# A change to a kernel

A Trainium2 kernel in raw Bass for eight cores. Each change is traced through the code before it is run; then its result is given, and at the end why.

## The inputs

The reference program's inputs, by name, type and shape, before any split over the cores:

~~~text
L0_attn_x: float32 [2, 2048, 256]
L0_attn_wq: float32 [256, 256]
L0_attn_bq: float32 [256]
L0_attn_wu: float32 [256, 256]
L0_attn_bu: float32 [256]
L0_ffn_ln_gamma: float32 [256]
L0_ffn_ln_beta: float32 [256]
L0_ffn_fc1_q: int32 [256, 1024]
L0_ffn_fc1_scales: float32 [2, 1024]
L0_ffn_fc1_bias: float32 [1024]
L0_ffn_fc2_q: int32 [1024, 256]
L0_ffn_fc2_scales: float32 [8, 256]
L0_ffn_fc2_bias: float32 [256]
~~~

## The kernel

This version passes the check below. Parts that the changes do not touch are left out, as marked.

~~~python
from contextlib import ExitStack
import numpy as np
import concourse.bass as bass
import concourse.mybir as mybir
F32 = mybir.dt.float32
F32R = mybir.dt.float32r
I32 = mybir.dt.int32
ALU = mybir.AluOpType
ACT = mybir.ActivationFunctionType
AX = mybir.AxisListType
NCORES = 8
P = 128
EMB = 256
HD = 16
CH = EMB // HD
ROWS = 512
GROUPS = ROWS // P
EH = EMB // P
PLACES = CH // EH
F = 1024
FC = F // P
EPS = 1e-5
SCALE = float(EMB) ** -0.5
# ... lines 24 to 27 left out
QT = 512
QS = P * CH // QT
VW = 32
K_ROWS = 4 * HD
COPIES = P // K_ROWS
LATER = GROUPS - 1
# ... lines 34 to 75 stand in the diff
        return nc.dram_tensor(name, shape, dt, kind=kind).ap()
    n_columns = 5 * EH + FC + FC * EH + EH * FC
    x_rows = dram("x_rows", [GROUPS, P, EMB])
    x_cols = dram("x_cols", [EH, P, ROWS])
    wq_t = dram("wq_t", [P, EH, EMB])
    wu_t = dram("wu_t", [P, EH, EMB])
    fc1_q = dram("fc1_q", [P, EH * F], I32)
    fc2_q = dram("fc2_q", [P, FC * EMB], I32)
    columns = dram("columns", [P, n_columns])
    bq_row = dram("bq_row", [1, EMB])
    out_cols = dram("out_cols", [EH, P, ROWS], kind="ExternalOutput")
    with ExitStack() as ctx:
        def sb(name, shape, dt=F32):
            return ctx.enter_context(nc.sbuf_tensor(name, shape, dt))
        def sem(name):
            return ctx.enter_context(nc.semaphore(name))
        with ExitStack() as early:
# ... lines 93 to 106 stand in the diff
        keys = sb("keys", [P, GROUPS, CH, P], F32R)
        queries = sb("queries", [P, GROUPS, PLACES, P], F32R)
        values = sb("values", [P, GROUPS, CH, VW])
        x_in = sb("x_in", [P, GROUPS, EMB])
        xT = sb("xT", [P, EH, ROWS])
        xn = sb("xn", [P, GROUPS, EMB])
        hn = sb("hn", [P, GROUPS, EMB])
        xnT = sb("xnT", [P, EH, ROWS])
# ... lines 115 to 117 left out
        wq_sb = sb("wq_sb", [P, EH, EMB])
        wu_sb = sb("wu_sb", [P, EH, EMB])
        w1_hi = sb("w1_hi", [P, EH * F], F32R)
        w2_hi = sb("w2_hi", [P, FC * EMB], F32R)
        cols = sb("cols", [P, n_columns])
# ... lines 123 to 128 stand in the diff
        b2_half = sb("b2_half", [P, EH])
        s2_quarter = sb("s2_quarter", [P, EH, FC])
        ident = sb("ident", [P, P])
# ... lines 132 to 139 left out
        length2 = sb("length2", [P, GROUPS, CH])
# ... lines 141 to 145 left out
        excess_top = sb("excess_top", [P, 1])
        excess_all = sb("excess_all", [1, 1])
        wide = sb("wide", [1, 1], I32)
# ... lines 149 to 168 left out
        bq_c, bu_c, gamma_c, beta_c, b2_c = (column(EH) for _ in range(5))
# ... lines 170 to 172 left out
        scores_ps = ctx.enter_context(nc.psum_tensor("scores", [P, SCORE_SLOTS * 2 * QT], F32))
        accs_ps = ctx.enter_context(nc.psum_tensor("accs", [P, 2 * QT], F32))
        score_ps = [scores_ps[:, i * 2 * QT:(i + 1) * 2 * QT] for i in range(SCORE_SLOTS)]
        acc_ps = [accs_ps[:, 0:QT], accs_ps[:, QT:2 * QT]]
        bank = [scores_ps[:, i * QT:(i + 1) * QT] for i in range(2 * SCORE_SLOTS)]
# ... lines 178 to 188 left out
        xn_ready = [sem("xn_first_ready"), sem("xn_rest_ready")]
        hn_ready = sem("hn_ready")
        x0_turned = sem("x0_turned")
        xnT_ready = [sem("xnT_first_ready"), sem("xnT_rest_ready")]
# ... lines 193 to 201 left out
        queries0_ready = sem("queries0_ready")
        keys0_ready = sem("keys0_ready")
        q_cols_ready = sem("q_cols_ready")
        q_hi_ready = sem("q_hi_ready")
        q_lo_ready = sem("q_lo_ready")
        stacked = [None] + [sem(f"stacked{g}") for g in range(1, GROUPS)]
        q_sq_ready = sem("q_sq_ready")
        values_ready = sem("values_ready")
        length2_ready = sem("length2_ready")
        own_top_ready = sem("own_top_ready")
        own_diag_ready = sem("own_diag_ready")
        tops_in_psum = sem("tops_in_psum")
        head_top_ready = sem("head_top_ready")
        shift_ready = sem("shift_ready")
# ... lines 216 to 222 left out
        side_in_psum = sem("side_in_psum")
        side_free = sem("side_free")
# ... lines 225 to 231 left out
        exp_u_ready = sem("exp_u_ready")
        gate_den_ready = sem("gate_den_ready")
# ... lines 234 to 239 stand in the diff
        pv_done = sem("pv_done")
        acc_turned = sem("acc_turned")
# ... lines 242 to 244 left out
        s_in_psum = sem("s_in_psum")
# ... lines 246 to 254 left out
        block = ctx.enter_context(nc.Block())
        PARTS = [slice(0, 1), slice(1, GROUPS)]
        def rows_of(g):
# ... lines 258 to 264 stand in the diff
            return again * GROUPS + g
        def shift_rows(g):
            return (y_hi if g < 2 else y_lo)[0:2, (g % 2) * FC // 2:(g % 2 + 1) * FC // 2, :]\
                .rearrange("r f n -> r (f n)").rearrange("r (c b n) -> r b c n", b=COPIES, n=P)
        STACKS = 2 * COPIES * 4
        def s_place(g, h):
# ... lines 271 to 277 stand in the diff
            sp.dma_start(wq_sb[:, :, :], wq_t).then_inc(wq_loaded, 16)
            sp.dma_start(bq_sb[:, :], bq_row).then_inc(bq_loaded, 16)
# ... lines 280 to 282 left out
            sp.dma_start(w1_int[:, :], fc1_q).then_inc(w_loaded[0], 16)
            sp.dma_start(w2_int[:, :], fc2_q).then_inc(w_loaded[1], 16)
            sp.dma_start(wu_sb[:, :, :], wu_t).then_inc(late_loaded, 16)
            sp.dma_start(xT[:, :, :], x_cols.rearrange("h p n -> p h n")).then_inc(late_loaded, 16)
            def stack(g, part, key_place, query_place):
                flat = part[:, g - 1, :, :].bitcast(F32)
                for copy in range(COPIES):
                    for place in key_place:
                        start = copy * K_ROWS + place * HD
                        sp.dma_start(keys[start:start + HD, g, :, :].bitcast(F32)
                                     .rearrange("d (c h) n -> d c (h n)", h=EH),
                                     flat.rearrange("p h n -> p (h n)")).then_inc(stacked[g], 16)
                    for place in query_place:
                        start = copy * K_ROWS + place * HD
                        sp.dma_start(queries[start:start + HD, g, :, :].bitcast(F32), flat[:, copy, :])\
                            .then_inc(stacked[g], 16)
# ... lines 299 to 407 left out
        def _(act):
# ... lines 409 to 411 left out
            act.activation(xnT[:, :, rows_of(0)], x0_ps.rearrange("p (h n) -> p h n", h=EH), ACT.Copy)\
                .then_inc(xnT_ready[0], 1)
            act.wait_ge(q0_hi_ready, 1)
            act.activation(key_rows[:, :, :, 0, :], q0_hi[:, :, :].bitcast(F32).unsqueeze(2)
                           .to_broadcast([P, CH, 2 * COPIES, HD]), ACT.Copy).then_inc(key_hi_spread, 1)
            act.wait_ge(q0_lo_ready, 1)
            act.activation(query_rows[:, :, 1, :, :], q0_lo[:, :, :].bitcast(F32).unsqueeze(2)
                           .to_broadcast([P, CH, 2, HD]), ACT.Copy).then_inc(query_lo_spread, 1)
            for i in range(2):
                act.wait_ge(query_bank_turned, i + 1)
                act.activation(queries[:, 0, i * 4:(i + 1) * 4, :].rearrange("p c n -> p (c n)"), query_bank[i], ACT.Copy)\
                    .then_inc(queries0_ready, 1)
            def tanh(again, f):
                n = again * FC + f
                act.wait_ge(side_free, side_count(again, FC1 + EH * f + EH - 1))
                if n >= 2:
                    act.wait_ge(y_ready, n - 1)
                act.activation(y_tanh[f % 2], y_pre[:, f % 3, :], ACT.Tanh, scale=0.5).then_inc(y_tanh_ready, 1)
# ... lines 430 to 452 stand in the diff
            with act.If(is_wide):
                for f in range(FC):
# ... lines 455 to 462 stand in the diff
                count = 0
                def link(ins):
# ... lines 465 to 467 left out
                each = range(groups.start, groups.stop)
# ... lines 469 to 504 left out
            def save_values(g, source):
                return dve.tensor_copy(values[:, g, :, 0:HD].rearrange("p (c h) d -> p h c d", h=EH),
                                       source.rearrange("p (h d c) -> p h c d", h=EH, d=HD))
            def lengths(g):
                dve.wait_ge(q_sq_ready, g + 1)
                dve.tensor_reduce(length2[:, g, :], q_sq[:, g, :].rearrange("p (c d) -> p c d", d=HD), AX.X, ALU.add)\
                    .then_inc(length2_ready, 1)
            def own_tops(first, last):
                dve.wait_ge(length2_ready, last)
                dve.tensor_reduce(own_top[:, first:last], length2[:, first:last, :], AX.X, ALU.max).then_inc(own_top_ready, 1)
                dve.wait_ge(own_top_ready, min(first, 1) + 1)
                for g in range(first, last):
                    dve.tensor_scalar(own_diag[:, max(g - 1, 0), :], ident[:, :], own_top[:, g:g + 1], None, ALU.mult)\
                        .then_inc(own_diag_ready, 1)
            def head_shifts(first, last, source):
                dve.tensor_reduce(head_top[:, first:last], source.rearrange("p (g n) -> p g n", n=P), AX.X, ALU.max)\
                    .then_inc(head_top_ready, 1)
                dve.wait_ge(head_top_ready, min(first, 1) + 1)
                dve.tensor_scalar(shift[:, first:last], head_top[:, first:last], -SCALE, None, ALU.mult)\
                    .then_inc(shift_ready, 1)
# ... lines 525 to 538 left out
            dve.tensor_copy(key_rows[:, :, :, 1, :], q0_lo[:, :, :].bitcast(F32).unsqueeze(2)
                            .to_broadcast([P, CH, 2 * COPIES, HD])).then_inc(key_lo_spread, 1)
# ... lines 541 to 543 left out
            def save_keys0(i):
                dve.wait_ge(key_bank_turned, i + 1)
                dve.tensor_copy(keys[:, 0, i * 4:(i + 1) * 4, :].rearrange("p c n -> p (c n)"), key_bank[i])\
                    .then_inc(keys0_ready, 1)
            save_keys0(0)
            dve.wait_ge(tops_in_psum, 1)
            head_shifts(0, 1, top0_ps)
            for i in range(1, 4):
                save_keys0(i)
            for _ in rest:
                pass
# ... lines 555 to 557 left out
                .then_inc(halves_ready, 1)
            for n in range(2):
# ... lines 560 to 566 stand in the diff
                dve.tensor_scalar(hT[:, h, :], bank_of(0, n), gamma_c[:, h:h + 1], beta_c[:, h:h + 1],
                                  ALU.mult, ALU.add).then_inc(side_free, 1)
            def fc1_sum(again, f, k):
                n, m = FC1 + EH * f + k, again * FC + f
                dve.wait_ge(side_in_psum, side_count(again, n))
                pre = y_pre[:, f % 3, :]
                if k == 0:
                    if m >= 3:
                        dve.wait_ge(y_ready, m - 2)
                    dve.tensor_scalar(pre, bank_of(again, n), s1_c[:, f, 0:1], b1_c[:, f:f + 1], ALU.mult, ALU.add)\
                        .then_inc(side_free, 1)
                else:
                    dve.wait_ge(side_free, side_count(again, n - 1))
                    dve.scalar_tensor_tensor(out=pre, in0=bank_of(again, n), scalar=s1_c[:, f, 1:2], in1=pre,
                                             op0=ALU.mult, op1=ALU.add).then_inc(side_free, 1)
            def hidden(again, f):
                m = again * FC + f
                dve.wait_ge(y_tanh_ready, m + 1)
                if m >= 2:
                    dve.wait_ge(y_lo_ready, m - 1)
                dve.scalar_tensor_tensor(out=y[f % 2], in0=y_tanh[f % 2], scalar=1.0, in1=y_pre[:, f % 3, :],
                                         op0=ALU.add, op1=ALU.mult).then_inc(y_ready, 1)
            def seed_u(again):
                dve.wait_ge(halves_ready, 2)
                dve.wait_ge(xnT_ready[0], 1)
                dve.wait_ge(xnT_ready[1], EH)
                for h in range(EH):
                    dve.tensor_scalar(u[:, h, :], xnT[:, h, :], b2_half[:, h:h + 1], None, ALU.add).then_inc(u_seeded, 1)
            def add_z(again, h, f):
                n = FC2 + FC * h + f
                dve.wait_ge(side_in_psum, side_count(again, n))
                if f == 0:
                    dve.wait_ge(u_seeded, EH * (again + 1))
                else:
                    dve.wait_ge(side_free, side_count(again, n - 1))
                dve.scalar_tensor_tensor(out=u[:, h, :], in0=bank_of(again, n), scalar=s2_quarter[:, h, f:f + 1],
                                         in1=u[:, h, :], op0=ALU.mult, op1=ALU.add).then_inc(side_free, 1)
            def clamp_u(again, h):
                dve.wait_ge(side_free, side_count(again, FC2 + FC * (h + 1) - 1))
                dve.tensor_scalar(gate_den[:, h, :], u[:, h, :], LARGEST_EXP, -LARGEST_EXP, ALU.min, ALU.max)\
                    .then_inc(clamped_ready, 1)
            def gate_reciprocal(again, h, g):
                dve.wait_ge(gate_den_ready, again * EH + h + 1)
                dve.reciprocal(gate[:, h, rows_of(g)], gate_den[:, h, rows_of(g)]).then_inc(gate_rec_ready, 1)
            def normalise(again, g):
# ... lines 612 to 638 left out
            def save_s(again, g):
# ... lines 640 to 647 left out
                for h in range(EH):
                    dve.wait_ge(s_in_psum, EH * n + h + 1)
                    s_part, bias = s_place(g, h), bu_c[:, h:h + 1]
                    if g < GROUPS - 1:
                        dve.tensor_scalar(s_cols[:, g, h, :], s_part, bias, None, ALU.add).then_inc(s_saved, 1)
                    else:
                        dve.scalar_tensor_tensor(out=s_cols[:, g, h, :], in0=s_part, scalar=bias, in1=gate[:, h, rows_of(g)],
                                                 op0=ALU.add, op1=ALU.mult).then_inc(s_saved, 1)
# ... lines 656 to 660 left out
            def excesses(part):
                if part < 2:
                    dve.wait_ge(w_hi_ready, part + 1)
                    dve.tensor_reduce(w_top[:, part:part + 1], (w1_hi, w2_hi)[part][:, :].bitcast(F32), AX.X, ALU.max,
                                      apply_absolute_value=True).then_inc(excess_ready, 1)
                    return
                dve.wait_ge(length2_ready, GROUPS)
                dve.tensor_reduce(excess_top[:, :], length2[:, :, :], AX.XY, ALU.max).then_inc(excess_ready, 1)
                dve.wait_ge(excess_ready, 3)
                dve.tensor_scalar(excess[:, 0:2], w_top[:, :], 1.0 / EXACT_INTEGER, None, ALU.mult).then_inc(excess_ready, 1)
                dve.tensor_scalar(excess[:, 2:3], excess_top[:, :], SCALE / BOUND_LIMIT, None, ALU.mult)\
# ... lines 672 to 748 stand in the diff
            with dve.If(is_wide):
                def rest_of_weights(n):
                    dve.wait_ge(w_loaded[n], 32)
                    dve.scalar_tensor_tensor(out=w_lo[:, :], in0=(w1_again, w2_again)[n][:, :], scalar=-128.0,
                                             in1=(w1_hi, w2_hi)[n][:, :].bitcast(F32), op0=ALU.add, op1=ALU.subtract)\
                        .then_inc(w_lo_ready, 1)
                rest_of_weights(0)
                seed_u(1)
                for f in range(FC):
                    for k in range(EH):
                        fc1_sum(1, f, k)
# ... lines 760 to 785 left out
        def _(pe):
            def turn_q(g, place):
                for h in range(EH):
                    mm = pe.transpose(place[:, h * P:(h + 1) * P], q_cols[:, g - 1, h, :], ident[:, :])
# ... lines 790 to 793 left out
            def turn_queries0(i):
                for c in range(4 * i, 4 * i + 4):
                    mm = pe.transpose(query_bank[i][:, (c % 4) * P:(c % 4 + 1) * P], query_rows[:, 2 * c:2 * c + 2, :, :, :]
                                      .bitcast(F32).rearrange("p c l r d -> p (c l r d)"), ident[:, :])
                mm.then_inc(query_bank_turned, 1)
            def turn_keys0(i):
                for t in range(4 * i, 4 * i + 4):
                    mm = pe.transpose(key_bank[i][:, (t % 4) * P:(t % 4 + 1) * P], key_rows[:, t, :, :, :].bitcast(F32)
                                      .rearrange("p r l d -> p (r l d)"), ident[:, :])
                mm.then_inc(key_bank_turned, 1)
            def head_tops(first, last, place):
                mm = pe.matmul(place, ones[:, :], own_diag[:, 0:last - first, :].rearrange("p g n -> p (g n)"),
                               start=True, stop=True)
                return mm
            pe.wait_ge(ident_ready, 2)
            keep_warm(accs_ps, WARM[0])
            pe.wait_ge(xn_ready[0], 1)
            for h in range(EH):
                mm = pe.transpose(x0_ps[:, h * P:(h + 1) * P], xn[:, 0, h * P:(h + 1) * P], ident[:, :])
            mm.then_inc(x0_turned, 1)
# ... lines 814 to 818 left out
            pe.wait_ge(xnT_ready[0], 1)
            for k in range(EH):
                mm = pe.matmul(q0_ps, xnT[:, k, rows_of(0)], wq_sb[:, k, :], start=False, stop=(k == EH - 1))
            mm.then_inc(q0_in_psum, 1)
# ... lines 823 to 825 left out
            turn_keys0(0)
            pe.wait_ge(query_hi_spread, 1)
# ... lines 828 to 844 stand in the diff
                else:
# ... lines 846 to 873 stand in the diff
                    if n == FC1:
# ... lines 875 to 895 stand in the diff
                for b in range(COPIES):
                    half = slice(b * K_ROWS, (b + 1) * K_ROWS)
                    mm = pe.matmul(target[:, b * QT:(b + 1) * QT], keys[half, g, c, :],
                                   queries[half, g, 4 * h:4 * h + 4, :].rearrange("p c n -> p (c n)"),
                                   start=True, stop=not shifted)
                if shifted:
                    for b in range(COPIES):
# ... lines 903 to 925 stand in the diff
                    if not again:
                        pe.wait_ge(values_ready, g + 1)
# ... lines 928 to 938 stand in the diff
                                   skip_group_check=True)
                if c == CH - 1:
                    mm.then_inc(pv_done, 1)
            def project(again, g):
                pe.wait_ge(late_loaded, 32)
# ... lines 944 to 950 stand in the diff
                            mm = pe.matmul(s_place(g, h), wu_sb[:, k, h * P:(h + 1) * P], attn_T[:, k, :],
                                           start=(k == 0), stop=(k == EH - 1))
                    mm.then_inc(s_in_psum, EH)
                else:
                    for k in range(EH):
                        pe.wait_ge(attn_T_ready, EH * n + k + 1)
                        for h in range(EH):
                            mm = pe.matmul(s_place(g, h), wu_sb[:, k, h * P:(h + 1) * P], attn_T[:, k, :],
# ... lines 959 to 990 stand in the diff
            with pe.If(is_wide):
                pe.wait_ge(s_saved, EH * GROUPS)
                pe.wait_ge(w_lo_ready, 1)
# ... lines 994 to 1000 stand in the diff
                        if t:
                            pe.wait_ge(rowmax_reduced, 2 * t + h - 1)
                        score(score_ps[h], t, h, False).then_inc(rowmax_scored, 1)
                pe.wait_ge(row_max_ready, 1)
# ... lines 1005 to 1011 stand in the diff
           L0_ffn_fc1_q, L0_ffn_fc1_scales, L0_ffn_fc1_bias, L0_ffn_fc2_q, L0_ffn_fc2_scales, L0_ffn_fc2_bias):
    from concourse.bass_utils import run_bass_kernel_spmd
    def halves(a):
# ... lines 1015 to 1019 left out
    x = np.asarray(L0_attn_x).reshape(NCORES, ROWS, EMB)
    wq_t = by_place(np.asarray(L0_attn_wq).T).reshape(EH, P, EMB).transpose(1, 0, 2)
    wu_t = np.asarray(L0_attn_wu).T.reshape(EH, 2, EH, 2, HD, EMB).transpose(1, 0, 3, 4, 2, 5).reshape(P, EH, EMB)
# ... lines 1023 to 1032 left out
    for core in range(NCORES):
# ... lines 1034 to 1036 left out
    done = run_bass_kernel_spmd(nc, in_maps, core_ids=list(range(NCORES)))
    rows = [done.results[core]["out_cols"].reshape(EMB, ROWS).T for core in range(NCORES)]
    return np.ascontiguousarray(np.concatenate(rows, axis=0).reshape(shape))
~~~

## The check

Each version is built for the chip and then run in the instruction-level simulator with its race detector on. The run must end, and the outputs must be finite and agree with the reference within bounds. A version can fail by a data race, a semaphore race, a deadlock, NaN or inf, wrong values, a read of memory that it has not written, or a refusal by the build. The simulator fills memory that was never written with NaN and refuses most reads of bytes that still belong to an earlier tile.

## Change 1, to the kernel above

~~~diff
--- before.py
+++ after.py
@@ -34,42 +34,49 @@
 WARM = (34, 6, 6, 18)
 HIDDEN_STEPS = 6
 REST_STEPS = 10
-RING = 9
+RING = 6
 SCORE_SLOTS = 3
 CHUNKS = GROUPS * CH
+HALVES = 2 * CHUNKS
 NEWTON = 3
 TURN_X, PROJECT_Q, ROWS_Q, TURN_H, TOP, FC1, FC2 = 0, 2, 4, 6, 8, 9, 9 + EH * FC
-CHECK = FC2 + EH * FC
-PROJECT_AT = 4
-SIDE_SLOTS = [t for t in range(CHUNKS) if 2 <= t % CH <= CH - 2 and (t < CH or t % CH != PROJECT_AT)][:CHECK + 1]
-def score_units():
-    return [(half, 1) for half in range(2 * CHUNKS)]
-UNITS = score_units()
-UNIT_OF = {first + i: k for k, (first, size) in enumerate(UNITS) for i in range(size)}
-LAST_UNIT_OF_SLOT_BEFORE = [max([UNIT_OF[n - SCORE_SLOTS] for n in range(first, first + size) if n >= SCORE_SLOTS], default=None)
-                            for first, size in UNITS]
-def passes():
-    batches, batch = [[0, 1]], []
-    for k in range(2, len(UNITS)):
-        batch.append(k)
-        if len(batch) == SCORE_SLOTS or k + 1 == len(UNITS):
-            batches.append(batch)
-            batch = []
-    order, t = [], 0
-    for batch in batches:
-        last = t
-        while last < CHUNKS and UNIT_OF[2 * last + 1] <= batch[-1] - SCORE_SLOTS:
-            last += 1
-        order.append((batch, list(range(t, last))))
-        t = last
-    order.append(([], list(range(t, CHUNKS))))
-    return order
-PASSES = passes()
-SCORED_BEFORE = {t: max(k for batch, _ in PASSES[:i + 1] for k in batch) for i, (_, chunks) in enumerate(PASSES) for t in chunks}
-for first, size in UNITS:
-    assert first % RING + size <= RING and first % SCORE_SLOTS + size <= SCORE_SLOTS
-for n in range(RING, 2 * CHUNKS):
-    assert SCORED_BEFORE[(n - RING) // 2] < UNIT_OF[n]
+SIDE = FC2 + EH * FC
+PROJECT_FROM = 4
+FIRST_SIDE = 2
+FULL_PERIODS = range(1, 14)
+def pe_order():
+    steps, half, t = [(range(0, SCORE_SLOTS), False, range(0), False)], SCORE_SLOTS, 0
+    for period in range(-(-CHUNKS // 3)):
+        full = period in FULL_PERIODS
+        for halves, before, chunks, behind in ((2, full, 1, True), (3, full, 2, False), (1, False, 0, not full)):
+            steps.append((range(half, min(half + halves, HALVES)), before, range(t, min(t + chunks, CHUNKS)), behind))
+            half, t = steps[-1][0].stop, steps[-1][2].stop
+    return steps
+STEPS = pe_order()
+def side_order():
+    places, unit, projected = {}, 0, 0
+    for i, (halves, before, chunks, behind) in enumerate(STEPS):
+        for behind_chunks, wanted, weighed in ((False, before, chunks.start), (True, behind, chunks.stop)):
+            g, c = divmod(weighed - 1, CH)
+            if not wanted or weighed <= FIRST_SIDE or weighed - 1 >= CHUNKS - 1 or (c < 1 and g) or c > CH - 2:
+                continue
+            if projected < g and c >= PROJECT_FROM:
+                places[i, behind_chunks] = ("project", projected), weighed - 1, halves.stop - 1
+                projected += 1
+            elif unit < SIDE:
+                places[i, behind_chunks] = unit, weighed - 1, halves.stop - 1
+                unit += 1
+    assert unit == SIDE and projected == GROUPS - 1
+    return places
+SIDE_PLACES = side_order()
+SIDE_AT = {unit: weighed for unit, weighed, _ in SIDE_PLACES.values() if unit in range(SIDE)}
+SCORED_AT = {unit: half for unit, _, half in SIDE_PLACES.values()}
+ORDER_OF_SIDES = [unit for unit, _, _ in SIDE_PLACES.values()]
+SIDES_BEFORE_PROJECT = [ORDER_OF_SIDES.index(("project", g)) - g for g in range(GROUPS - 1)]
+HEAD_OF_SIDE = [(SIDE_AT[n] - 1) // CH for n in range(SIDE)]
+WEIGHED_BEFORE = {n: chunks.start for halves, _, chunks, _ in STEPS for n in halves}
+for n in range(RING, HALVES):
+    assert (n - RING) // 2 < WEIGHED_BEFORE[n]
 def build_program():
     nc = bass.Bass("TRN2", target_bir_lowering=False, num_devices=NCORES)
     def dram(name, shape, dt=F32, kind="ExternalInput"):
@@ -93,14 +100,12 @@
             w1_again = early.enter_context(nc.sbuf_tensor("w1_again", [P, EH * F], I32))
             w2_again = early.enter_context(nc.sbuf_tensor("w2_again", [P, FC * EMB], I32))
             w_lo = early.enter_context(nc.sbuf_tensor("w_lo", [P, FC * EMB], F32R))
+            w1_int = early.enter_context(nc.sbuf_tensor("w1_int", [P, EH * F], I32))
+            w2_int = early.enter_context(nc.sbuf_tensor("w2_int", [P, FC * EMB], I32))
             key_rows = early.enter_context(nc.sbuf_tensor("key_rows", [P, CH, 2 * COPIES, 2, HD], F32R))
             query_rows = early.enter_context(nc.sbuf_tensor("query_rows", [P, CH, 2, 2, HD], F32R))
-            w1_int = early.enter_context(nc.sbuf_tensor("w1_int", [P, EH * F], I32))
-            w2_int = early.enter_context(nc.sbuf_tensor("w2_int", [P, FC * EMB], I32))
             q0_hi = early.enter_context(nc.sbuf_tensor("q0_hi", [P, CH, HD], F32R))
             q0_lo = early.enter_context(nc.sbuf_tensor("q0_lo", [P, CH, HD], F32R))
-            q_cols = early.enter_context(nc.sbuf_tensor("q_cols", [P, LATER, EH, P], F32))
-            own_diag = early.enter_context(nc.sbuf_tensor("own_diag", [P, LATER, P], F32))
         ring = sb("ring", [P, RING, 2 * QT])
         y_hi = sb("y_hi", [P, FC, ROWS], F32R)
         y_lo = sb("y_lo", [P, FC, ROWS], F32R)
@@ -123,6 +128,8 @@
         bq_sb = sb("bq_sb", [1, EMB])
         q_hi = sb("q_hi", [P, LATER, EH, P], F32R)
         q_lo = sb("q_lo", [P, LATER, EH, P], F32R)
+        q_cols = sb("q_cols", [P, LATER, EH, P])
+        own_diag = sb("own_diag", [P, LATER, P])
         q_sq = sb("q_sq", [P, GROUPS, EMB])
         y_pre = sb("y_pre", [P, 3, ROWS])
         u = sb("u", [P, EH, ROWS])
@@ -234,6 +241,7 @@
         gate_rec_ready = sem("gate_rec_ready")
         gate_ready = sem("gate_ready")
         excess_ready = sem("excess_ready")
+        check_in_psum = sem("check_in_psum")
         wide_ready = sem("wide_ready")
         scored = sem("scored")
         exped = sem("exped")
@@ -258,7 +266,6 @@
             return slice(g * P, (g + 1) * P)
         def rows_of_part(n):
             return slice(PARTS[n].start * P, PARTS[n].stop * P)
-        SIDE = CHECK + 1
         def side_count(again, n):
             return SIDE + n - FC1 + 1 if again else n + 1
         def group_count(again, g):
@@ -271,7 +278,7 @@
             return acc_ps[g % 2][:, h * P:(h + 1) * P] if g < GROUPS - 1 else bank[h][:, 0:P]
         query_bank = [bank[4], acc_ps[0]]
         key_bank = [bank[5], acc_ps[1], acc_ps[0], acc_ps[1]]
-        x0_ps, q0_ps, top0_ps = bank[0][:, 0:EH * P], bank[1][:, 0:EMB], bank[5][:, 0:P]
+        x0_ps, q0_ps, top0_ps = bank[0][:, 0:EH * P], bank[1][:, 0:EMB], bank[3][:, 0:P]
         @block.sync
         def _(sp):
             sp.dma_start(x_in[:, 0, :], x_rows[0]).then_inc(x_loaded[0], 16)
@@ -430,23 +437,20 @@
             def exp_u(again, h):
                 act.wait_ge(clamped_ready, again * EH + h + 1)
                 act.activation(gate_den[:, h, :], gate_den[:, h, :], ACT.Exp, scale=-1.0).then_inc(exp_u_ready, 1)
-            def exponential(again, k):
-                first, size = UNITS[k]
-                g = first // (2 * CH)
-                if not again and first % (2 * CH) == 0:
+            def exponential(again, n):
+                g = n // (2 * CH)
+                if not again and n % (2 * CH) == 0:
                     act.wait_ge(shift_ready, min(g, 1) + 1)
-                act.wait_ge(scored, again * len(UNITS) + k + 1)
-                slot, place = first % SCORE_SLOTS, first % RING
-                act.activation(ring[:, place:place + size, :].rearrange("p s n -> p (s n)"),
-                               scores_ps[:, slot * 2 * QT:(slot + size) * 2 * QT], ACT.Exp,
+                act.wait_ge(scored, again * HALVES + n + 1)
+                act.activation(ring[:, n % RING, :], score_ps[n % SCORE_SLOTS], ACT.Exp,
                                bias=0.0 if again else shift[:, g:g + 1], scale=SCALE).then_inc(exped, 1)
-            for k in range(len(UNITS)):
-                exponential(0, k)
+            for n in range(HALVES):
+                exponential(0, n)
                 for f in range(FC):
-                    if k == SCORED_BEFORE[SIDE_SLOTS[FC1 + EH * f + 1]] + 1:
+                    if n == SCORED_AT[FC1 + EH * f + 1]:
                         tanh(0, f)
                 for h in range(EH):
-                    if k == SCORED_BEFORE[SIDE_SLOTS[FC2 + FC * (h + 1) - 1]] + 2:
+                    if n == SCORED_AT[FC2 + FC * (h + 1) - 1] + 2:
                         exp_u(0, h)
             act.wait_ge(wide_ready, 1)
             is_wide = act.value_load(wide[0:1, 0:1])
@@ -455,8 +459,8 @@
                     tanh(1, f)
                 for h in range(EH):
                     exp_u(1, h)
-                for k in range(len(UNITS)):
-                    exponential(1, k)
+                for n in range(HALVES):
+                    exponential(1, n)
         @block.vector
         def _(dve):
             def layer_norm(src, dst, groups, step, loaded, done):
@@ -560,7 +564,7 @@
                 dve.wait_ge(xn_ready[n], PARTS[n].stop - PARTS[n].start)
             hidden_norm = layer_norm(xn, hn, slice(0, GROUPS), ln_step[2], None, hn_ready)
             def bank_of(again, n):
-                return acc_ps[1 if again else (SIDE_SLOTS[n] // CH + 1) % 2]
+                return acc_ps[1 if again else (HEAD_OF_SIDE[n] + 1) % 2]
             def turn_h(h):
                 n = TURN_H + h
                 dve.wait_ge(side_in_psum, n + 1)
@@ -672,77 +676,82 @@
                     .then_inc(excess_ready, 1)
                 dve.wait_ge(excess_ready, 5)
                 dve.tensor_reduce(excess_top[:, :], excess[:, :], AX.X, ALU.max).then_inc(excess_ready, 1)
-            for t in range(CHUNKS):
-                g, c = divmod(t, CH)
-                if g and c == 0:
-                    normalise(0, g - 1)
-                    if g == 1:
-                        seed_u(0)
-                    if g < 3:
-                        excesses(g - 1)
-                if g and c == PROJECT_AT:
-                    save_s(0, g - 1)
-                if t in SIDE_SLOTS:
-                    n = SIDE_SLOTS.index(t)
-                    if n < PROJECT_Q:
-                        h = n - TURN_X
-                        dve.wait_ge(side_in_psum, n + 1)
-                        dve.tensor_copy(xnT[:, h, rows_of_part(1)], bank_of(0, n)[:, 0:LATER * P]).then_inc(xnT_ready[1], 1)
-                        dve.wait_ge(xnT_ready[1], h + 1)
-                        dve.sem_inc(side_free, 1)
-                    elif n < ROWS_Q:
-                        h = n - PROJECT_Q
-                        dve.wait_ge(side_in_psum, n + 1)
-                        dve.tensor_scalar(q_cols[:, :, h, :], bank_of(0, n)[:, 0:LATER * P].rearrange("p (g n) -> p g n", n=P),
-                                          bq_c[:, h:h + 1], None, ALU.add).then_inc(q_cols_ready, 1)
-                        dve.wait_ge(q_cols_ready, h + 1)
-                        dve.sem_inc(side_free, 1)
-                    elif n < TURN_H:
-                        groups = (1, 2) if n == ROWS_Q else (3,)
-                        dve.wait_ge(side_in_psum, n + 1)
-                        for i, q in enumerate(groups):
-                            save_values(q, bank_of(0, n)[:, i * EMB:(i + 1) * EMB]).then_inc(values_ready, 1)
-                        dve.wait_ge(values_ready, groups[-1] + 1)
-                        dve.sem_inc(side_free, 1)
-                    elif n < TOP:
-                        turn_h(n - TURN_H)
-                        if n == TURN_H:
-                            for q in range(1, GROUPS):
-                                lengths(q)
-                            own_tops(1, GROUPS)
-                    elif n == TOP:
-                        dve.wait_ge(side_in_psum, n + 1)
-                        head_shifts(1, GROUPS, bank_of(0, n)[:, 0:LATER * P])
-                        dve.wait_ge(shift_ready, 2)
-                        dve.sem_inc(side_free, 1)
-                    elif n < FC2:
-                        fc1_sum(0, *divmod(n - FC1, EH))
-                    elif n < CHECK:
-                        add_z(0, *divmod(n - FC2, FC))
+            def side(n):
+                if n < PROJECT_Q:
+                    h = n - TURN_X
+                    dve.wait_ge(side_in_psum, n + 1)
+                    dve.tensor_copy(xnT[:, h, rows_of_part(1)], bank_of(0, n)[:, 0:LATER * P]).then_inc(xnT_ready[1], 1)
+                    dve.wait_ge(xnT_ready[1], h + 1)
+                    dve.sem_inc(side_free, 1)
+                elif n < ROWS_Q:
+                    h = n - PROJECT_Q
+                    dve.wait_ge(side_in_psum, n + 1)
+                    dve.tensor_scalar(q_cols[:, :, h, :], bank_of(0, n)[:, 0:LATER * P].rearrange("p (g n) -> p g n", n=P),
+                                      bq_c[:, h:h + 1], None, ALU.add).then_inc(q_cols_ready, 1)
+                    dve.wait_ge(q_cols_ready, h + 1)
+                    dve.sem_inc(side_free, 1)
+                elif n < TURN_H:
+                    groups = (1, 2) if n == ROWS_Q else (3,)
+                    dve.wait_ge(side_in_psum, n + 1)
+                    for i, q in enumerate(groups):
+                        save_values(q, bank_of(0, n)[:, i * EMB:(i + 1) * EMB]).then_inc(values_ready, 1)
+                    dve.wait_ge(values_ready, groups[-1] + 1)
+                    dve.sem_inc(side_free, 1)
+                elif n < TOP:
+                    turn_h(n - TURN_H)
+                    if n == TURN_H:
+                        for q in range(1, GROUPS):
+                            lengths(q)
+                        own_tops(1, GROUPS)
+                elif n == TOP:
+                    dve.wait_ge(side_in_psum, n + 1)
+                    head_shifts(1, GROUPS, bank_of(0, n)[:, 0:LATER * P])
+                    dve.wait_ge(shift_ready, 2)
+                    dve.sem_inc(side_free, 1)
+                elif n < FC2:
+                    fc1_sum(0, *divmod(n - FC1, EH))
+                else:
+                    add_z(0, *divmod(n - FC2, FC))
+                if FC1 + EH + 1 <= n < FC1 + EH * (FC + 1) + 1 and (n - FC1 - 1) % EH == 0:
+                    hidden(0, (n - FC1 - 1) // EH - 1)
+                if n < TURN_H - 1:
+                    for _ in range(HIDDEN_STEPS):
+                        next(hidden_norm, None)
+                if n == TURN_H - 1:
+                    for _ in hidden_norm:
+                        pass
+                if n == FC2 + FC:
+                    excesses(2)
+                if n >= FC2 and (n - FC2 + 1) % FC == 0:
+                    clamp_u(0, (n - FC2) // FC)
+            def side_at(i, behind):
+                if (i, behind) in SIDE_PLACES:
+                    what = SIDE_PLACES[i, behind][0]
+                    if what in range(SIDE):
+                        side(what)
                     else:
-                        dve.wait_ge(side_in_psum, n + 1)
-                        dve.tensor_reduce(excess_all[:, :], bank_of(0, n)[0:1, 0:P], AX.X, ALU.max).then_inc(excess_ready, 1)
-                        dve.wait_ge(excess_ready, 7)
-                        dve.sem_inc(side_free, 1)
-                        dve.tensor_scalar(wide[:, :], excess_all[:, :], 1.0, None, ALU.is_gt).then_inc(wide_ready, 1)
-                    if FC1 + EH + 1 <= n < FC1 + EH * (FC + 1) + 1 and (n - FC1 - 1) % EH == 0:
-                        hidden(0, (n - FC1 - 1) // EH - 1)
-                    if n < TURN_H - 1:
-                        for _ in range(HIDDEN_STEPS):
-                            next(hidden_norm, None)
-                    if n == TURN_H - 1:
-                        for _ in hidden_norm:
-                            pass
-                    if n == FC2 + FC:
-                        excesses(2)
-                    if n >= FC2 and (n - FC2 + 1) % FC == 0:
-                        clamp_u(0, (n - FC2) // FC)
-                for g in range(GROUPS):
-                    if t == SIDE_SLOTS[FC2 + FC] + 2 + g:
-                        gate_reciprocal(0, 0, g)
-                    if t == SIDE_SLOTS[-1] + 3:
-                        gate_reciprocal(0, 1, g)
+                        save_s(0, what[1])
+            for i, (_, _, chunks, _) in enumerate(STEPS):
+                side_at(i, False)
+                for t in chunks:
+                    g, c = divmod(t, CH)
+                    if c == CH - 1 and g < GROUPS - 1:
+                        normalise(0, g)
+                        if g == 0:
+                            seed_u(0)
+                        if g < 2:
+                            excesses(g)
+                    for q in range(GROUPS):
+                        if t == SIDE_AT[FC2 + FC] + 2 + q:
+                            gate_reciprocal(0, 0, q)
+                        if t == SIDE_AT[SIDE - 1] + 2:
+                            gate_reciprocal(0, 1, q)
+                side_at(i, True)
             normalise(0, GROUPS - 1)
+            dve.wait_ge(check_in_psum, 1)
+            dve.tensor_reduce(excess_all[:, :], acc_ps[0][0:1, 0:P], AX.X, ALU.max).then_inc(excess_ready, 1)
+            dve.wait_ge(excess_ready, 7)
+            dve.tensor_scalar(wide[:, :], excess_all[:, :], 1.0, None, ALU.is_gt).then_inc(wide_ready, 1)
             save_s(0, GROUPS - 1)
             dve.wait_ge(wide_ready, 1)
             is_wide = dve.value_load(wide[0:1, 0:1])
@@ -828,17 +837,21 @@
             pe.wait_ge(query_lo_spread, 1)
             turn_queries0(0)
             turn_queries0(1)
+            pe.wait_ge(own_diag_ready, 1)
+            head_tops(0, 1, top0_ps).then_inc(tops_in_psum, 1)
             turn_keys0(1)
             def side(again, n):
-                place = acc_ps[1 if again else (SIDE_SLOTS[n] // CH + 1) % 2]
+                place = acc_ps[1 if again else (HEAD_OF_SIDE[n] + 1) % 2]
                 done = side_count(again, n)
-                if n:
-                    pe.wait_ge(side_free, done - 1)
-                if not again and SIDE_SLOTS[n] >= CH:
-                    g, c = divmod(SIDE_SLOTS[n], CH)
-                    pe.wait_ge(acc_turned, EH * g)
-                    if c > PROJECT_AT:
+                if not again and HEAD_OF_SIDE[n]:
+                    g = HEAD_OF_SIDE[n]
+                    if HEAD_OF_SIDE[n - 1] < g:
+                        pe.wait_ge(acc_turned, EH * g)
+                    if n == SIDES_BEFORE_PROJECT[g - 1]:
                         pe.wait_ge(s_saved, EH * g)
+                def side_is_free():
+                    if n:
+                        pe.wait_ge(side_free, done - 1)
                 if again:
                     w1, w2 = [w_lo, w_lo, w1_hi, w1_hi], [w_lo, w_lo, w2_hi, w2_hi]
                     parts = [1, 0, 1, 0]
@@ -846,28 +859,33 @@
                     w1, w2, parts = [w1_hi] * 2, [w2_hi] * 2, [1, 0]
                 if n < PROJECT_Q:
                     h = n - TURN_X
-                    pe.wait_ge(xn_ready[1], LATER)
                     if n == 0:
                         pe.wait_ge(keys0_ready, 4)
+                    pe.wait_ge(xn_ready[1], LATER)
+                    side_is_free()
                     for i in range(LATER):
                         mm = pe.transpose(place[:, i * P:(i + 1) * P], xn[:, 1 + i, h * P:(h + 1) * P], ident[:, :])
                 elif n < ROWS_Q:
                     h = n - PROJECT_Q
                     pe.wait_ge(xnT_ready[1], EH)
+                    side_is_free()
                     for k in range(EH):
                         mm = pe.matmul(place[:, 0:LATER * P], wq_sb[:, k, h * P:(h + 1) * P], xnT[:, k, rows_of_part(1)],
                                        start=(k == 0), stop=(k == EH - 1))
                 elif n < TURN_H:
                     pe.wait_ge(q_cols_ready, EH)
+                    side_is_free()
                     for i, g in enumerate((1, 2) if n == ROWS_Q else (3,)):
                         mm = turn_q(g, place[:, i * EMB:(i + 1) * EMB])
                 elif n < TOP:
                     h = n - TURN_H
                     pe.wait_ge(hn_ready, GROUPS)
+                    side_is_free()
                     for g in range(GROUPS):
                         mm = pe.transpose(place[:, g * P:(g + 1) * P], hn[:, g, h * P:(h + 1) * P], ident[:, :])
                 elif n == TOP:
                     pe.wait_ge(own_diag_ready, GROUPS)
+                    side_is_free()
                     mm = head_tops(1, GROUPS, place[:, 0:LATER * P])
                 elif n < FC2:
                     f, k = divmod(n - FC1, EH)
@@ -875,21 +893,20 @@
                         pe.wait_ge(hT_hi_ready, EH)
                         pe.wait_ge(hT_lo_ready, EH)
                         pe.wait_ge(w_hi_ready, 1)
+                    side_is_free()
                     for i, (w, lo) in enumerate(zip(w1, parts)):
                         mm = pe.matmul(place, w[:, k * F + f * P:k * F + (f + 1) * P], (hT_hi, hT_lo)[lo][:, k, :],
                                        start=(i == 0), stop=(i == len(parts) - 1))
-                elif n < CHECK:
+                else:
                     h, f = divmod(n - FC2, FC)
                     if n == FC2:
                         pe.wait_ge(w_hi_ready, 2)
                     pe.wait_ge(y_hi_ready, again * FC + f + 1)
                     pe.wait_ge(y_lo_ready, again * FC + f + 1)
+                    side_is_free()
                     for i, (w, lo) in enumerate(zip(w2, parts)):
                         mm = pe.matmul(place, w[:, f * EMB + h * P:f * EMB + (h + 1) * P], (y_hi, y_lo)[lo][:, f, :],
                                        start=(i == 0), stop=(i == len(parts) - 1))
-                else:
-                    pe.wait_ge(excess_ready, 6)
-                    mm = pe.transpose(place[0:1, 0:P], excess_top[:, :], ident[:, :])
                 mm.then_inc(side_in_psum, 1)
             def score(target, t, h, shifted):
                 g, c = divmod(t, CH)
@@ -903,23 +920,21 @@
                         mm = pe.matmul(target[:, b * QT:(b + 1) * QT], ones_r[:, :], shift_rows(g)[:, b, 4 * h:4 * h + 4, :],
                                        start=False, stop=True)
                 return mm
-            def score_unit(again, k):
-                first, size = UNITS[k]
-                if LAST_UNIT_OF_SLOT_BEFORE[k] is not None:
-                    pe.wait_ge(exped, again * len(UNITS) + LAST_UNIT_OF_SLOT_BEFORE[k] + 1)
-                for half in range(first, first + size):
-                    t, h = divmod(half, 2)
-                    g, c = divmod(t, CH)
-                    if not again and g == 0:
+            def score_half(again, n):
+                t, h = divmod(n, 2)
+                g, c = divmod(t, CH)
+                if not again and g == 0:
+                    if c % 4 == 0 and h == 0:
                         pe.wait_ge(keys0_ready, c // 4 + 1)
-                        if t == 0:
-                            pe.wait_ge(queries0_ready, h + 1)
-                        if k == 2:
-                            pe.wait_ge(head_top_ready, 1)
-                    elif not again and c == 0 and h == 0:
-                        pe.wait_ge(stacked[g], 16 * STACKS)
-                    mm = score(score_ps[half % SCORE_SLOTS], t, h, again)
-                mm.then_inc(scored, 1)
+                    if t == 0:
+                        pe.wait_ge(queries0_ready, h + 1)
+                    if n == 1:
+                        pe.wait_ge(head_top_ready, 1)
+                elif not again and c == 0 and h == 0:
+                    pe.wait_ge(stacked[g], 16 * STACKS)
+                if n >= SCORE_SLOTS:
+                    pe.wait_ge(exped, again * HALVES + n - SCORE_SLOTS + 1)
+                score(score_ps[n % SCORE_SLOTS], t, h, again).then_inc(scored, 1)
             def weigh(again, t):
                 g, c = divmod(t, CH)
                 if c == 0:
@@ -928,11 +943,11 @@
                         if g == 0:
                             pe.wait_ge(value_ones_ready, 1)
                             pe.wait_ge(keys0_ready, CH // 4)
-                        pe.wait_ge(side_free, len([s for s in SIDE_SLOTS if s < t]))
+                        pe.wait_ge(side_free, len([n for n in SIDE_AT if SIDE_AT[n] <= t]))
                     n = group_count(again, g)
                     if n >= 2:
                         pe.wait_ge(s_saved, EH * (n - 1))
-                pe.wait_ge(exped, again * len(UNITS) + UNIT_OF[2 * t + 1] + 1)
+                pe.wait_ge(exped, again * HALVES + 2 * t + 2)
                 for q in range(QS):
                     mm = pe.matmul(acc_ps[g % 2][q * VW:(q + 1) * VW, :], values[:, g, c, :],
                                    ring[:, (2 * t + q // 2) % RING, q % 2 * QT:(q % 2 + 1) * QT], start=(c == 0), stop=(c == CH - 1),
@@ -944,7 +959,7 @@
                 n = group_count(again, g)
                 if g < GROUPS - 1:
                     if not again:
-                        pe.wait_ge(side_free, len([s for s in SIDE_SLOTS if s < (g + 1) * CH + PROJECT_AT]))
+                        pe.wait_ge(side_free, SIDES_BEFORE_PROJECT[g])
                     pe.wait_ge(attn_T_ready, EH * (n + 1))
                     for h in range(EH):
                         for k in range(EH):
@@ -959,32 +974,30 @@
                                            start=(k == 0), stop=(k == EH - 1))
                             if k == EH - 1:
                                 mm.then_inc(s_in_psum, 1)
+            def side_at(again, i, behind):
+                if (i, behind) in SIDE_PLACES:
+                    what = SIDE_PLACES[i, behind][0]
+                    if what not in range(SIDE):
+                        project(again, what[1])
+                    elif not again:
+                        side(again, what)
             def attention(again):
-                for i, (batch, chunks) in enumerate(PASSES):
-                    for k in batch:
-                        score_unit(again, k)
-                    if i == 0 and not again:
-                        pe.wait_ge(own_diag_ready, 1)
-                        head_tops(0, 1, top0_ps).then_inc(tops_in_psum, 1)
-                        pe.wait_ge(queries0_ready, 2)
-                        turn_keys0(2)
-                        pe.wait_ge(keys0_ready, 2)
-                        turn_keys0(3)
+                for i, (halves, _, chunks, _) in enumerate(STEPS):
+                    for n in halves:
+                        score_half(again, n)
+                        if n == 1 and not again:
+                            turn_keys0(2)
+                            pe.wait_ge(keys0_ready, 2)
+                            turn_keys0(3)
+                    side_at(again, i, False)
                     for t in chunks:
-                        first = t == chunks[0]
-                        if first:
-                            side_of(again, t)
                         weigh(again, t)
-                        if not first:
-                            side_of(again, t)
+                    side_at(again, i, True)
+                if not again:
+                    pe.wait_ge(excess_ready, 6)
+                    pe.transpose(acc_ps[0][0:1, 0:P], excess_top[:, :], ident[:, :]).then_inc(check_in_psum, 1)
                 keep_warm(score_ps[2], WARM[3])
                 project(again, GROUPS - 1)
-            def side_of(again, t):
-                g, c = divmod(t, CH)
-                if g and c == PROJECT_AT:
-                    project(again, g - 1)
-                elif not again and t in SIDE_SLOTS:
-                    side(again, SIDE_SLOTS.index(t))
             attention(0)
             pe.wait_ge(wide_ready, 1)
             is_wide = pe.value_load(wide[0:1, 0:1])
@@ -994,7 +1007,7 @@
                 for n in range(FC1, FC2):
                     side(1, n)
                 pe.wait_ge(w_lo_ready, 2)
-                for n in range(FC2, CHECK):
+                for n in range(FC2, SIDE):
                     side(1, n)
                 for t in range(CHUNKS):
                     for h in range(2):
@@ -1005,7 +1018,7 @@
                 pe.transpose(score_ps[2][0:CHUNKS, 0:P], row_max[:, :], ident[:, :]).then_inc(row_max_turned, 1)
                 pe.wait_ge(ones_r_ready, 1)
                 pe.wait_ge(shift_stacked, 16 * 4)
-                pe.wait_ge(side_free, side_count(1, CHECK - 1))
+                pe.wait_ge(side_free, side_count(1, SIDE - 1))
                 attention(1)
     return nc
 def kernel(L0_attn_x, L0_attn_wq, L0_attn_bq, L0_attn_wu, L0_attn_bu, L0_ffn_ln_gamma, L0_ffn_ln_beta,
~~~

### Trace

1. The diff, in order.
- Constants: `RING` 9→6. Score units give way to single halves (`HALVES`=128). `pe_order`, `side_order`, `SIDE_AT`, `SCORED_AT`, `HEAD_OF_SIDE`, `SIDES_BEFORE_PROJECT` are new. `SIDE`=41, where 42 stood.
- Early stack: `w1_int`/`w2_int` move ahead of `key_rows`; `q_cols`, `own_diag` become permanent.
- New semaphore `check_in_psum`; `top0_ps` moves from bank 5 to bank 3.
- ACT: `exponential` per half; new places for `tanh`, `exp_u`.
- DVE: `side(n)`, `side_at`, a loop over `STEPS`; `normalise` moves to c=15; the excess check moves to the end.
- PE: `head_tops` before `turn_keys0(1)`; `side`, `score_half`, `weigh`, `project`, `attention` rewritten; check transpose into `acc_ps[0]`.

2. `STEPS`. Step 0 scores halves 0..2. Period p scores 3+6p, 4+6p and weighs 3p; scores 5..7+6p and weighs 3p+1, 3p+2; scores 8+6p. Period 20 ends at half 127 with chunk 62; period 21 weighs 63 only. The ring assert: n=6 gives 0<1, n=13 gives 3<4, n=16 gives 5<6, n=127 gives 60<61. It holds.
Can ACT overwrite a ring place that PE still reads? Half 6 takes place 0, read by weigh 0. ACT waits `scored` 7, incremented by a matmul behind weigh 0; the Trainium skill's TensorE page says matmuls start and complete in program order. Closed.

3. Progress of scoring and weighing. `score_half` n waits `exped` n-2, so half n-3; weigh t waits `exped` 2t+2. Weigh 0 needs halves 0,1 of step 0; weigh 3p+2 needs half 6p+5, and 6p+7 has been scored. No cycle.

4. `side_order` by hand, j being the chunk last weighed. p0: u0 at j=2. p1: u1 at 2, u2,u3 at 3. p2: u4 at 5, u5,u6 at 6. p3: u7..u9. p4: u10..u12. p5: u13 at 14 (15 skipped). p6: u14 at 17, u15,u16 at 18. p7: project 0 at 20, u17,u18 at 21. p8..p10: u19..u27, the last at 30. p11: 32 skipped, u28,u29 at 33. p12: u30 at 35, project 1 and u31 at 36. p13: u32 at 38, u33,u34 at 39. p14: u35 at 42, u36 at 44. p15: u37 at 45. p16: u38 at 50. p17: u39 at 51, project 2 at 53. p18: u40 at 54. So unit=41 and projected=3; the assert holds. `SIDES_BEFORE_PROJECT`=[17,31,40].
`what in range(SIDE)` with a tuple is plainly False, no error.

5. Side banks. Although `SIDE_AT` already holds weighed-1, `HEAD_OF_SIDE` subtracts 1 again. Off by one? Only c=0 would shift, and `c < 1 and g` excludes it; heads are 0 for u0..13, 1 for u14..27, 2 for u28..37, 3 for u38..40. Right.
Sides of group g use the other accumulator. u14, u28, u38 wait `acc_turned` 2, 4, 6. u17, u31, u40 wait `s_saved` 2, 4, 6 behind the projects. Projects wait `side_free` 17, 31, 40. Weigh 16, 32, 48 wait `side_free` 14, 28, 38, and weigh 32, 48 also `s_saved` 2, 4. Every reuse of an acc bank before the check is ordered. u0 writes acc 1 after `keys0_ready` 4.

6. Prologue banks. Slots: 0 is banks 0,1; 1 is banks 2,3; 2 is banks 4,5. `head_tops` writes bank 3; half 1 is the first to overwrite it and waits `head_top_ready` 1, incremented by the DVE reduce that reads it. Half 2 overwrites banks 4, 5: ACT read bank 4 (`queries0_ready` 1) and DVE bank 5 (`keys0_ready` 1), both waited. `turn_keys0(2)` writes acc 0, `query_bank[1]`, after half 1's `queries0_ready` 2. `turn_keys0(3)` writes acc 1 after `keys0_ready` 2. Weigh 0 waits `keys0_ready` 4.
Half 0 overwrites `q0_ps`; its DVE reads stand ahead of `save_keys0(0)` as far as printed.
Does the earlier wait `own_diag_ready` 1 hang? DVE needs only `key_bank_turned` 1 for `save_keys0(0)`, and it then waits `tops_in_psum`; nothing printed there needs `turn_keys0(1)` sooner. The `own_tops(0, 1)` call itself is left out, but must lie ahead of `save_keys0(0)`, since what follows it there is printed. Closed.

7. SBUF aliasing. `w1_again`, `w2_again`, `w_lo` take 0–24 KiB, which is `ring` (6×4 KiB). `w1_int`, `w2_int` take 24–40, which is `y_hi`. `key_rows` 40–48, `query_rows` 48–52, `q0_hi`, `q0_lo` 52–54 lie under `y_lo` (40–56).
Could `y_lo` be written over `key_rows` still being read? Its data come after `y_ready`, thus after DVE's `hidden(0,0)`, and DVE had passed `key_bank_turned` 4. PE issued the query turns and all key turns before that increment and completes matmuls in order. The ACT and DVE writers were waited for by PE (`query_lo_spread` in print; the neighbouring waits are partly left out). Ordered. The `y_lo` writer's own lines are left out. Space shrinks: 12 KiB less in the ring against 4.5 KiB made permanent.

8. ACT waits. `tanh(0,0)` follows exp 28 for u10, placed in p4 before weigh 12, behind halves 27,28. Middle: `tanh(0,5)` follows exp 52; u20 comes behind weigh 24, which needs `exped` 50. Last: `tanh(0,7)` follows exp 61 for u24. PE never needs a later exponential to reach the side. `hidden(0,0)` runs at u12, with tanh 0 free to run. `hidden(0,7)` runs at FC2+1=26, while PE needs y 7 first at u32. No cycle.
`exp_u(0,0)` follows exp 84 and waits the clamp at u32; `gate_reciprocal(0,0,0)` at t=41 sits behind u34 on DVE, and PE scores half 84 before u34. `exp_u(0,1)` follows exp 114; the reciprocals at t=56 need half 114 of the same step, and PE's weighs do not need DVE there. No cycle in the printed lines; the `gate_den_ready` producer is left out.

9. DVE order. `normalise(0,0)` at t=15 comes after u13, matching PE; `normalise(0,1)` at t=31 after u27; `normalise(0,2)` at t=47. PE issues each `pv_done` without waiting for a later DVE item. `excesses(0)` needs `w_hi_ready` 1, already met at u9; `excesses(1)` needs 2, met at u25. `excesses(2)` runs at u33. The increments then total 6.

10. The check transpose. PE waits only `excess_ready` 6, met near u33, yet it writes acc 0, which u40's `add_z` reads at j=54. Is there a race, with no `side_free` 41 wait? DVE's `clamp_u(0,1)` waits `side_free` 41 before incrementing `clamped_ready` to 2. ACT waits 2 in `exp_u(0,1)` after exp 114, so exps 115..127 come later. PE's weigh 63 waits `exped` 128 before the transpose. The read of u40 is therefore ordered through `clamped_ready` and `exped`. Project 2's data in acc 0 were saved, `s_saved` 6 at u40. Group 3 is in acc 1, so the transpose does not disturb DVE's `normalise(0,3)`.
DVE then waits `check_in_psum` 1, reduces (seventh `excess_ready`), waits 7 and writes `wide`. PE's transpose does not depend on `normalise(0,3)`. Closed.

11. Second pass. `side_count(1, FC1)`=42, so u9 waits 41, exactly the first pass's total. `scored` and `exped` offset by `HALVES`, one increment per half. `wide_ready` now comes later; the other waiters' lines are partly left out, but the printed ones stand after their first-pass work. Left-out lines cannot be searched for removed names such as `UNITS`.

12. Weighing: every printed reuse closes. The riskiest new access is the check transpose into `acc_ps[0]` without a direct wait for u40, closed by `act.wait_ge(clamped_ready, again * EH + h + 1)` together with weigh 63's `exped` wait. What remains is in the left-out Pool and SP lines. The forecast is a pass.

Verdict before the run: it passes the check (chance of passing: 80 in 100).

### Result

The version passed the check.

## Why change 1 passed

A near version failed with a data race:

~~~text
PsumBankConflict: PSUM bank conflict (core 0): DVE READ(accs) and the earlier PE WRITE(accs) both use PSUM bank 7, partitions 0-31, and nothing orders them: the earlier instruction is PE instruction #455 and engine DVE is only synchronized with PE instructions through #447.
Prior Instruction I-2514 :  PE Matmult out=[dt.float32@accs_set+640:[[1024, 128], [1, 128]]] in=[dt.float32@attn_T_set+128:[[256, 128], [1, 128]], dt.float32@wu_sb_set+384:[[512, 128], [1, 128]]] start_tensor_calc=False stop_tensor_calc=True tile_size=(128, 128) tile_position=(0, 0)  update:S[s_in_psum]+=2
[cut]
~~~

From that version to this one:

~~~diff
--- before.py
+++ after.py
@@ -72,5 +72,6 @@
 SIDE_AT = {unit: weighed for unit, weighed, _ in SIDE_PLACES.values() if unit in range(SIDE)}
 SCORED_AT = {unit: half for unit, _, half in SIDE_PLACES.values()}
-PROJECT_AT = {unit[1]: weighed for unit, weighed, _ in SIDE_PLACES.values() if unit not in range(SIDE)}
+ORDER_OF_SIDES = [unit for unit, _, _ in SIDE_PLACES.values()]
+SIDES_BEFORE_PROJECT = [ORDER_OF_SIDES.index(("project", g)) - g for g in range(GROUPS - 1)]
 HEAD_OF_SIDE = [(SIDE_AT[n] - 1) // CH for n in range(SIDE)]
 WEIGHED_BEFORE = {n: chunks.start for halves, _, chunks, _ in STEPS for n in halves}
@@ -847,5 +848,5 @@
                     if HEAD_OF_SIDE[n - 1] < g:
                         pe.wait_ge(acc_turned, EH * g)
-                    if SIDE_AT[n - 1] <= PROJECT_AT[g - 1] <= SIDE_AT[n]:
+                    if n == SIDES_BEFORE_PROJECT[g - 1]:
                         pe.wait_ge(s_saved, EH * g)
                 def side_is_free():
@@ -959,5 +960,5 @@
                 if g < GROUPS - 1:
                     if not again:
-                        pe.wait_ge(side_free, len([n for n in range(SIDE) if SCORED_AT[n] < SCORED_AT["project", g]]))
+                        pe.wait_ge(side_free, SIDES_BEFORE_PROJECT[g])
                     pe.wait_ge(attn_T_ready, EH * (n + 1))
                     for h in range(EH):
~~~

The place that broke in the near version was the bank shared by a group's projection and the next group's side work. Project 1 writes `acc_ps[1]`; sides u28..u37 use it too. In period 12 one step scores halves 75 and 76, runs u30, weighs chunk 36, then projects group 1.

The near version waited for sides with `SCORED_AT[n] < SCORED_AT["project", g]`. Both entries are 76, so u30 was not counted: project 1 waited for `side_free` 30, while u30's read by DVE is the 31st increment. The message fits: the matmul at `accs_set+640` is project 1's h=1 half in bank 7, and DVE was synchronised only through PE #447. Four matmuls of weigh 36 and four of the projection end at #455, so #447 is likely u30's last matmul and the unnamed DVE read likely `add_z`.

Here `SIDES_BEFORE_PROJECT` takes positions in the issue order, giving 17, 31 and 40, and `pe.wait_ge(side_free, SIDES_BEFORE_PROJECT[g])` waits for u30. Projects 0 and 2 got 17 and 40 from the old count as well. The other replaced condition, for `s_saved`, picks u17, u31 and u40 in both versions; the near version also picks u32, where that count is already reached, so project 1's wait is the only wait that gets stronger. The deciding rule, from the message and the Trainium skill's PSUM page, is that two engines' accesses to one bank and quadrant must be ordered. The simulator's pass leaves the chip run: not run.

The trace in hindsight. The forecast was right. Step 5 decided it: it gave the projections' waits as 17, 31 and 40, and step 4's order puts u30 before project 1, so 31 includes u30. Step 12 ranked the check transpose as riskiest; the near run shows that project 1's wait was a place that did break. Step 6 inferred where the left-out `own_tops` call stands; steps 7 and 8 rested partly on left-out writers of `y_lo` and `gate_den_ready`. The pass shows that the checker found no fault there; it settles nothing about the chip.

To carry over. When a wait count is computed from a schedule table, check that its key separates items placed in the same step: count what is issued before the waiting instruction, and look for ties in a coarser key such as the last half scored.
